# A change to a kernel

A Trainium2 kernel in raw Bass. Each change is traced through the code before it is run; then its result is given, and at the end why.

## The inputs

From the reference program:

~~~python
kernel_name = 'mk_recurrent_d2_jaxref_r8_415e50'
~~~

The reference program's inputs, by name, type and shape:

~~~text
L0_attn_x: float32 [8, 512, 128]
L0_attn_Wg: float32 [128, 128]
L0_attn_bg: float32 [128]
L0_attn_Wv: float32 [128, 128]
L0_attn_bv: float32 [128]
L0_attn_Wd: float32 [128, 128]
L0_attn_bd: float32 [128]
L0_ffn_macro_w: float32 [128, 4]
L0_ffn_micro_w: float32 [4, 128, 2]
L0_ffn_gate_w: float32 [8, 128, 256]
L0_ffn_up_w: float32 [8, 128, 256]
L0_ffn_down_w: float32 [8, 256, 128]
L1_attn_Wq: float32 [128, 128]
L1_attn_bq: float32 [128]
L1_attn_Wk: float32 [128, 128]
L1_attn_bk: float32 [128]
L1_attn_Wv: float32 [128, 128]
L1_attn_bv: float32 [128]
L1_attn_Wo: float32 [128, 128]
L1_attn_bo: float32 [128]
L1_ffn_gate_w: float32 [8, 128]
L1_ffn_w1: float32 [8, 128, 128]
L1_ffn_w2: float32 [8, 128, 128]
L1_ffn_w3: float32 [8, 128, 128]
L1_ffn_w1s: float32 [1, 128, 128]
L1_ffn_w2s: float32 [1, 128, 128]
L1_ffn_w3s: float32 [1, 128, 128]
~~~

## The kernel

This version passes the check below. Parts that the changes do not touch are left out, as marked.

~~~python
import math
from contextlib import ExitStack
import concourse.bass as bass
from concourse import mybir
ALU = mybir.AluOpType
ACT = mybir.ActivationFunctionType
AX_X = mybir.AxisListType.X
F32 = mybir.dt.float32
I32 = mybir.dt.int32
U32 = mybir.dt.uint32
F32R = mybir.dt.float32r
P = 128
SEQS = 8
TPS = 4
SEQ = TPS * P
TILES = SEQS * TPS
PARTS = 2
PSEQ = (3, 5)
PT = tuple(n * TPS for n in PSEQ)
P0 = (0, PT[0])
GROUPS = 4
EPG = 2
F0 = 256
FULL = PT[0] - GROUPS + 1
FT = TILES + GROUPS - 1
SORTED = FT
ROWS_AT = FULL
Y_FIRST = PT[0] + GROUPS
Y_TILES = (0, Y_FIRST, SORTED)
ZEROED = SORTED + SORTED % 2
STEPS = 11
ROW = P + EPG
HC = EPG * F0 // P
E1 = 8
TOPK1 = 2
PAIRS = E1 // 2
W13 = 2 * E1 * P
W13S = W13 + 2 * P
UNITS = E1 + 1
SLOTS = 2 * UNITS
GU0 = EPG * F0
D0 = HC * P
NR = GROUPS + GROUPS * EPG
T_GY = (23, 27)
T_TURN = 27
XN_BANKS = (6, 5, 4, 6, 5, 6, 5, 6)
PLACE_BANKS = (3, 7)
ON_DVE = (1, 2)
LATE = 2
TURN_AFTER = (2, 4)
WARM = 8
REC_BANKS = (SEQS - LATE) * (6,) + LATE * (5,)
BANKS = (0, 1, 7)
CHUNK = TPS // 2
SCORE_BANKS = (6, 6, 4, 4)
SCORES_AT = (0, 0, 2, 2)
MASKED_AT = (1, 1, 3, 3)
FIRST_SCORES_AT = (5, 5, 6, 6)
FIRST_MASKED_AT = (6, 6, 7, 7)
KEYS_AT, STATE_AT = 3, 6
FIRST_KEYS_AT, FIRST_STATE_AT = 7, 9
RING = 3
AHEAD = 2
LN_EPS = 1e-5
TOPK_EPS = 1e-9
ATT_EPS = 1e-6
MAGIC = float(1 << 23)
C_ID, C_LOWER, C_CAUSAL, C_ONES = (i * P for i in range(4))
C_FALL = C_CAUSAL + SEQ
C_TILE = C_FALL + E1
C_BEFORE = C_TILE + FT
CONSTS = C_BEFORE + E1 * E1
def gated_recurrent_moe_two_layers(
    nc, x, consts, router0, attn0_w, attn0_b, gate_up0, down0,
    attn1_w, attn1_b, wo1, bo1, w13, w2, out,
):
    ctx = ExitStack()
    with ctx:
        def sb(name, shape, dt=F32):
            return ctx.enter_context(nc.sbuf_tensor(name, shape, dt))
        def sem(name):
            return ctx.enter_context(nc.semaphore(name))
        sorted_rows = nc.dram_tensor("sorted_rows", [ZEROED * P, ROW], F32, kind="Internal").ap()
        sorted_y = nc.dram_tensor("sorted_y", [SORTED * P, P], F32, kind="Internal").ap()
        x_t = x.rearrange("b (t p) d -> b p t d", p=P)
        out_t = out.rearrange("b (t p) d -> b p t d", p=P)
        rows_t = sorted_rows.rearrange("(n p) c -> p n c", p=P)
        y_t = sorted_y.rearrange("(n p) c -> p n c", p=P)
        score_rows = nc.dram_tensor("score_rows", [2, TPS * E1, P], F32, kind="Internal").ap()
        ps = ctx.enter_context(nc.psum_tensor("ps", [P, 8, 512], F32))
# ... lines 91 to 105 left out
        w2s = sb("w2s", [P, (E1 + 1) * P])
# ... lines 107 to 179 left out
        state = sb("state", [P, P + 1])
        s1 = sb("s1", [P, TPS, P])
        gf = sb("gf", [P, SEQ])
        xc0_round = sb("xc0_round", [P, SEQ], F32R)
        xc0_rest = sb("xc0_rest", [P, SEQ], F32R)
        def in_one_place(earlier, last):
            def size(buffers):
                return sum(-(-4 * math.prod(shape[1:]) // 32) * 32 for _, shape, _ in buffers)
            short = max(map(size, earlier)) - size(last)
            if short > 0:
                last = last + [(last[0][0] + "_rest", [P, short // 4], F32)]
            old = []
            for buffers in earlier:
                with ExitStack() as place:
                    old += [place.enter_context(nc.sbuf_tensor(*b)) for b in buffers]
            new = [sb(*b) for b in last]
            return old + (new[:-1] if short > 0 else new)
        w0_raw, w0_rest = in_one_place([[("w0_raw", [P, GROUPS * 2 * GU0], F32)]], [("w0_rest", [P, GROUPS * 2 * GU0], F32R)])
        at, w0_round = in_one_place(
            [[("at", [P, TPS, SEQ], F32)]], [("w0_round", [P, GROUPS * 2 * GU0], F32R)])
        w13_raw, w13_rest = in_one_place([[("w13_raw", [P, W13S], F32)]], [("w13_rest", [P, W13S], F32R)])
        sg0, xc1_round, xc1_rest = in_one_place(
            [[("sg0", [P, 2, 512], F32)]], [("xc1_round", [P, SEQ], F32R), ("xc1_rest", [P, SEQ], F32R)])
        xc_round, xc_rest = (xc0_round, xc1_round), (xc0_rest, xc1_rest)
        td, scan, w13_round, of = in_one_place(
            [[("td", [P, 2, SEQ], F32), ("scan", [P, 2, SEQ], F32)]],
            [("w13_round", [P, W13S], F32R), ("of", [P, SEQ], F32)])
        h0, h0T, gu = in_one_place(
            [[("h0", [P, 2, 512], F32), ("h0T", [P, 2, 512], F32)]], [("gu", [P, RING, 2, SEQ], F32)])
        HALF_E = E1 // 2 * SEQ
        spread = ((sorted_sb[:, 0:Y_FIRST, :].rearrange("p n c -> p (n c)")[:, 0:HALF_E], w0_raw[:, 0:HALF_E]),
                  (w0_raw[:, HALF_E:2 * HALF_E], w0d[:, 0:HALF_E]))
        names = """dummy_set warm ident_in consts_in attn0_in attn1_in experts0_in down0_in experts1_in zeroed zero_tile pool_const
            chain vars rstd_at rstds normed_act normed_dve turned xnT_ready routed scored
            counted placed tot_out slots_ready group_ready bias0_ready bias1_ready
            rec_mm rec_act rec_keep rec_x rec_scan rec_turned rec_out fused fused_out
            w0_rounded w0_split f_turned f_xT f_xr f_gate f_up f_sg f_h f_hT f_hTs f_down f_y
            c_gy c_var c_rstd c_xn c_turned c_xT c_round c_rest w13_split c_q c_k c_relu c_expq c_qkT
            c_v c_lg c_lgm c_exp c_scores c_scoreT c_scoreT_out c_a c_at c_keys c_keys_out c_state c_state_out c_num c_s1
            m_gu m_free m_sg m_h m_y m_gf m_gfT m_of m_xo score_stored""".split()
        s = {n: sem(n) for n in names}
        x_in = [sem(f"x_in{q}") for q in range(SEQS)]
        sorted_in = [sem(f"sorted_in{h}") for h in range(PARTS)]
        y_stored = [sem(f"y_stored{h}") for h in range(PARTS)]
        spread_in = [sem(f"spread_in{i}") for i in range(2)]
        gathered = [sem(f"gathered{q}") for q in range(SEQS)]
        o_stored = sem("o_stored")
        def wait(eng, name, value):
            if not (isinstance(value, int) and value <= 0):
                eng.wait_ge(s[name] if isinstance(name, str) else name, value)
        scattered = [sem(f"scattered{h}") for h in range(PARTS)]
        def part_of(q):
            return 0 if q < PSEQ[0] else 1
        def normed_by(eng, q):
            if q in ON_DVE:
                eng.wait_ge(s["normed_dve"], ON_DVE.index(q) + 1)
            else:
                eng.wait_ge(s["normed_act"], q + 1 - sum(d < q for d in ON_DVE))
        def seq_of(tiles, q):
            return tiles[:, bass.ds(q * TPS, TPS), :]
        def tile_at(tiles, n):
            return tiles[:, bass.ds(n, 1), :].rearrange("p o c -> p (o c)")
        block = ctx.enter_context(nc.Block())
        @block.sync
        def _(sp):
            def load_x(q):
                sp.dma_start(xa[:, TPS * q:TPS * (q + 1), :], x_t[q]).then_inc(x_in[q], 16)
# ... lines 247 to 267 left out
            sp.dma_start(w13_raw[:, :], w13[:, 0:W13S]).then_inc(s["experts1_in"], 16)
            sp.dma_start(w2s[:, :], w2).then_inc(s["experts1_in"], 16)
            for h, n in enumerate((slice(0, FULL), slice(FULL, SORTED))):
                sp.wait_ge(scattered[h], 16 * PT[h])
                sp.dma_start(sorted_sb[:, n, :], rows_t[:, n, :]).then_inc(sorted_in[h], 16)
            def store_y(h):
                sp.wait_ge(s["f_y"], Y_TILES[h + 1])
                n = slice(Y_TILES[h], Y_TILES[h + 1])
                sp.dma_start(y_t[:, n, :], sorted_sb[:, n, 0:P]).then_inc(y_stored[h], 16)
            def store_scores(k):
                sp.wait_ge(s["c_scoreT_out"], k + 1)
                sp.dma_start(score_rows[k % 2], scoreT[:, :]).then_inc(s["score_stored"], 16)
                sp.wait_ge(s["score_stored"], 16 * (k + 1))
            def spread_scores(k, half):
                rows_of = score_rows[k % 2].rearrange("r p -> (r p)")[half * HALF_E:(half + 1) * HALF_E]
                sp.dma_start(spread[k % 2][half], rows_of.unsqueeze(0).broadcast_to([P, HALF_E])).then_inc(spread_in[half], 16)
            def store_out(j, part=slice(0, TPS)):
                sp.dma_start(out_t[j][:, part, :], xa[:, TPS * j + part.start:TPS * j + part.stop, :]).then_inc(o_stored, 16)
            store_y(0)
            store_scores(0)
# ... lines 288 to 292 left out
            for j in range(SEQS):
                if j > 0:
                    sp.wait_ge(s["m_xo"], j)
                    store_out(j - 1)
                if j + 1 < SEQS:
                    store_scores(j + 1)
                    if j > 0:
                        sp.wait_ge(s["m_free"], SLOTS * j)
                    spread_scores(j + 1, 0)
                    spread_scores(j + 1, 1)
            for i in range(2):
                sp.wait_ge(s["m_xo"], SEQS + i)
                store_out(SEQS - 1, slice(2 * i, 2 * i + 2))
            sp.wait_ge(o_stored, 16 * (SEQS + 1))
# ... lines 307 to 309 left out
        def _(pool):
# ... lines 311 to 317 left out
            for q in range(SEQS):
                pool.wait_ge(s["vars"], q + 1)
                part = slice(q * TPS, (q + 1) * TPS)
                pool.tensor_tensor(rstd[:, part], var[:, part], minus_half[:, :], ALU.pow).then_inc(s["rstd_at"], 1)
                pool.wait_ge(s["rstd_at"], q + 1)
                pool.tensor_tensor(nmr[:, part], nmr[:, part], rstd[:, part], ALU.mult).then_inc(s["rstds"], 1)
            pool.wait_ge(s["zeroed"], 16)
            def scatter(h):
                pool.wait_ge(s["slots_ready"], h + 1)
                for q in range(PSEQ[0]) if h == 0 else (SEQS - 1,):
                    normed_by(pool, q)
                for t in range(P0[h], P0[h] + PT[h]):
                    pool.indirect_dma_start(
                        sorted_rows, bass.IndirectOffsetOnAxis(ap=slot[:, t:t + 1], axis=0),
                        rows[:, t, :], None).then_inc(scattered[h], 16)
            scatter(0)
            scatter(1)
            def gather(b, part=slice(0, TPS)):
                pool.wait_ge(y_stored[part_of(b)], 16)
                for t in range(TPS * b + part.start, TPS * b + part.stop):
                    pool.indirect_dma_start(
                        ya[:, t, :], None, sorted_y[0:P * Y_TILES[part_of(b) + 1]],
                        bass.IndirectOffsetOnAxis(ap=slot[:, t:t + 1], axis=0)).then_inc(gathered[b], 16)
            def split_w13(p):
                c = slice(4 * P * p, min(4 * P * (p + 1), W13S))
                pool.tensor_copy(w13_round[:, c], w13_raw[:, c]).then_inc(s["w13_split"], 1)
                pool.wait_ge(s["w13_split"], 2 * p + 1)
                pool.tensor_tensor(w13_rest[:, c], w13_raw[:, c], w13_round[:, c].bitcast(F32),
                                   ALU.subtract).then_inc(s["w13_split"], 1)
            def scales(k):
                pool.wait_ge(s["c_var"], k + 1)
                wait(pool, "c_xn", k)
                pool.tensor_tensor(rstd1[:, :], var1[:, :], minus_half[:, 0:TPS], ALU.pow).then_inc(s["c_rstd"], 1)
                pool.wait_ge(s["c_rstd"], 2 * k + 1)
                pool.tensor_tensor(nmr1[:, :], nmr1[:, :], rstd1[:, :], ALU.mult).then_inc(s["c_rstd"], 1)
            def rest_of(k):
                pool.wait_ge(s["c_round"], k + 1)
                wait(pool, "m_gu", SLOTS * (k - 1))
                pool.tensor_tensor(xc_rest[k % 2][:, :], xn1T[:, :], xc_round[k % 2][:, :].bitcast(F32),
                                   ALU.subtract).then_inc(s["c_rest"], 1)
            def query_or_key(k, i):
                pool.wait_ge(s["c_expq"], k + 1)
                wait(pool, "c_a", TPS * k)
                wait(pool, ("c_num", "c_keys")[i], k)
                pool.tensor_tensor((qT, kT)[i][:, :], relu_qk[:, i, :], exp_qk[:, i, :], ALU.add).then_inc(s["c_qkT"], 1)
            def hidden1(j, e):
                pool.wait_ge(s["m_sg"], UNITS * j + e + 1)
                pool.wait_ge(s["m_free"], SLOTS * j + 2 * e + 2)
                pool.tensor_tensor(gu[:, e % RING, 1, :], gu[:, e % RING, 0, :], gu[:, e % RING, 1, :],
                                   ALU.mult).then_inc(s["m_h"], 1)
            def result1(j):
                pool.wait_ge(s["m_of"], j + 1)
                pool.tensor_tensor(seq_of(xa, j), of[:, :].rearrange("p (t d) -> p t d", d=P), seq_of(xa, j),
                                   ALU.add).then_inc(s["m_xo"], 1)
            pool.wait_ge(s["rec_turned"], SEQS)
            pool.wait_ge(s["rec_scan"], SEQS)
# ... lines 374 to 384 left out
            for j in range(SEQS):
                hidden1(j, 1)
                if 0 < j < SEQS - 1:
                    query_or_key(j + 1, 1)
                hidden1(j, 2)
                if j + 1 < SEQS:
                    rest_of(j + 1)
                hidden1(j, 3)
                if j + 2 < SEQS:
                    scales(j + 2)
                if j == 0:
                    query_or_key(1, 1)
                hidden1(j, 4)
                if 0 < j < SEQS - 1:
                    query_or_key(j + 1, 0)
                if j > 0:
                    result1(j - 1)
                hidden1(j, 5)
                if j < PSEQ[1]:
                    gather(PSEQ[0] + j, slice(0, 2))
                if j == 0:
                    query_or_key(1, 0)
                hidden1(j, 6)
                if j < PSEQ[1]:
                    gather(PSEQ[0] + j, slice(2, 4))
                hidden1(j, 7)
                hidden1(j, 8)
        @block.scalar
        def _(act):
            act.wait_ge(s["dummy_set"], 1)
            nc.scalar.activation(dummy[:, 1:2], dummy[:, 0:1], ACT.Silu).then_inc(s["warm"], 1)
            def normalise(q):
                act.wait_ge(s["rstds"], q + 1)
                for t in range(TPS * q, TPS * (q + 1)):
                    last = nc.scalar.activation(rows[:, t, 0:P], xa[:, t, :], ACT.Identity, bias=nmr[:, t:t + 1],
                                                scale=rstd[:, t:t + 1])
                last.then_inc(s["normed_act"], 1)
            def xnT_out(q):
                act.wait_ge(s["turned"], q + 1)
                nc.scalar.copy(xnT[:, q * SEQ:(q + 1) * SEQ], ps[:, XN_BANKS[q], :]).then_inc(s["xnT_ready"], 1)
            def router_tanh(h):
                act.wait_ge(s["routed"], sum(PSEQ[:h + 1]))
                wait(act, "counted", h)
                nc.scalar.activation(th_r[:, 0:PT[h], :], ps[:, 7, 0:PT[h] * NR].rearrange("p (t r) -> p t r", r=NR),
                                     ACT.Tanh, scale=0.5).then_inc(s["scored"], 1)
            def rec_tanh(q):
                par = q % 2
                act.wait_ge(s["rec_mm"], q + 1)
                wait(act, "rec_scan", q - 1)
                nc.scalar.activation(td[:, par, :], ps[:, 3 * par + 2, :], ACT.Tanh, bias=a0bh[:, 2:3],
                                     scale=0.5).then_inc(s["rec_keep"], 1)
# ... lines 436 to 441 left out
            def rec_out(q):
                act.wait_ge(s["rec_turned"], q + 1)
                nc.scalar.copy(seq_of(sT, q), ps[:, REC_BANKS[q], :].rearrange("p (t d) -> p t d", d=P)).then_inc(s["rec_out"], 1)
            def round_w0(g):
                c = slice(2 * GU0 * g, 2 * GU0 * (g + 1))
                nc.scalar.copy(w0_round[:, c], w0_raw[:, c]).then_inc(s["w0_rounded"], 1)
            act.wait_ge(s["pool_const"], 5)
# ... lines 449 to 479 left out
            def sxT_out(n, par):
                act.wait_ge(s["f_turned"], n + 1)
                nc.scalar.copy(sx_round[:, par, :], ps[:, 7, 0:P]).then_inc(s["f_xT"], 1)
            def gate_silu(n, par):
                act.wait_ge(s["f_gate"], n + 1)
                wait(act, "f_h", n - 1)
                nc.scalar.activation(sg0[:, par, :], ps[:, par, :], ACT.Silu).then_inc(s["f_sg"], 1)
            def h0T_late(n):
                act.wait_ge(s["f_hT"], n + 1)
                nc.scalar.copy(h0T[:, n % 2, :], ps[:, 4, :]).then_inc(s["f_hTs"], 1)
            def result_late(n):
                act.wait_ge(s["f_down"], n + 1)
                nc.scalar.copy(sorted_sb[:, n, 0:P], ps[:, 6, 0:P]).then_inc(s["f_y"], 1)
            def late_slot(n):
                gate_silu(n, n % 2)
                if n + 1 < SORTED:
                    sxT_out(n + 1, 1 - n % 2)
                if n > 0:
                    h0T_late(n - 1)
                if n > 1:
                    result_late(n - 2)
            def gy_silu(k):
                act.wait_ge(gathered[k], 16 * TPS)
                wait(act, "c_var", k)
                nc.scalar.activation(gy[:, :].rearrange("p (t d) -> p t d", d=P), seq_of(ya, k), ACT.Silu).then_inc(s["c_gy"], 1)
            def normalised(k):
                act.wait_ge(s["c_rstd"], 2 * (k + 1))
                wait(act, "c_turned", k)
                for t in range(TPS):
                    last = nc.scalar.activation(xn1[:, t, :], xa[:, TPS * k + t, :], ACT.Identity, bias=nmr1[:, t:t + 1],
                                                scale=rstd1[:, t:t + 1])
                last.then_inc(s["c_xn"], 1)
            def xn1T_out(k, bank):
                act.wait_ge(s["c_turned"], k + 1)
                wait(act, "c_k", k)
                wait(act, "c_rest", k)
                nc.scalar.copy(xn1T[:, :], ps[:, bank, :]).then_inc(s["c_xT"], 1)
            def round_of(k):
                act.wait_ge(s["c_xT"], k + 1)
                wait(act, "m_gu", SLOTS * (k - 1))
                nc.scalar.copy(xc_round[k % 2][:, :], xn1T[:, :]).then_inc(s["c_round"], 1)
            def relu(k, i, bank):
                act.wait_ge(s[("c_q", "c_k")[i]], k + 1)
                wait(act, "c_qkT", 2 * k)
                nc.scalar.activation(relu_qk[:, i, :], ps[:, bank, :], ACT.Relu, bias=a1b[:, i:i + 1])
                nc.scalar.activation(exp_qk[:, i, :], ps[:, bank, :], ACT.Relu, bias=a1bn[:, i:i + 1],
                                     scale=-1.0).then_inc(s["c_relu"], 1)
            def softmax_exp(k):
                act.wait_ge(s["c_lgm"], k + 1)
                nc.scalar.activation(e1[:, :, :], lg[:, :, :], ACT.Exp).then_inc(s["c_exp"], 1)
            def feature_exp(k):
                act.wait_ge(s["c_relu"], 2 * (k + 1))
                nc.scalar.activation(exp_qk[:, :, :], exp_qk[:, :, :], ACT.Exp, scale=-1.0).then_inc(s["c_expq"], 1)
            def scoreT_out(k, bank):
                act.wait_ge(s["c_scoreT"], k + 1)
                wait(act, "score_stored", 16 * k)
                nc.scalar.copy(scoreT[:, :], ps[0:TPS * E1, bank, 0:P]).then_inc(s["c_scoreT_out"], 1)
            def keys_out(j):
                act.wait_ge(s["c_keys"], j + 1)
                wait(act, "c_state", j)
                nc.scalar.copy(key_rows[:, :, :], ps[:, 5, 0:CHUNK * P].rearrange("p (t d) -> p t d", d=P)).then_inc(s["c_keys_out"], 1)
            def state_out(j):
                act.wait_ge(s["c_state"], j + 1)
                wait(act, "c_num", j)
                nc.scalar.copy(state[:, :], ps[:, 5, 0:P + 1]).then_inc(s["c_state_out"], 1)
            def unit_silu(j, e):
                if e == 0:
                    act.wait_ge(s["m_gu"], SLOTS * j + 1)
                    wait(act, "m_h", E1 * (j - 1) + 6)
                    nc.scalar.activation(gu[:, 0, 0, :], ps[:, BANKS[0], :], ACT.Silu).then_inc(s["m_sg"], 1)
                else:
                    act.wait_ge(s["m_free"], SLOTS * j + 2 * e + 1)
                    nc.scalar.activation(gu[:, e % RING, 0, :], gu[:, e % RING, 0, :], ACT.Silu).then_inc(s["m_sg"], 1)
            def final_silu(j):
                act.wait_ge(s["m_y"], UNITS * (j + 1))
                wait(act, "m_gfT", j)
                nc.scalar.activation(gf[:, :], ps[:, 3, :], ACT.Silu).then_inc(s["m_gf"], 1)
            sxT_out(0, 0)
            rec_tanh(SEQS - 1)
# ... lines 559 to 588 left out
            for j in range(SEQS):
                k = j + 1
                for u in range(SLOTS):
                    if u == 0:
                        unit_silu(j, 0)
                    if u == 11 and k + 1 < SEQS:
                        normalised(k + 1)
                    if u % 2 and u > 2:
                        unit_silu(j, u // 2)
                    if u == (KEYS_AT if j > 0 else FIRST_KEYS_AT):
                        keys_out(j)
                    if u == (STATE_AT if j > 0 else FIRST_STATE_AT):
                        state_out(j)
                    if u == 4 and j > 0:
                        final_silu(j - 1)
                    if j == 0:
# ... lines 605 to 609 left out
                            relu(1, 1, 5)
                        if u == 6:
                            softmax_exp(1)
                            feature_exp(1)
                        if u == 12:
                            scoreT_out(1, 4)
                    if u == 1 and 0 < j < SEQS - 1:
                        softmax_exp(k)
                        feature_exp(k)
                    if u == (1 if j == 0 else 5) and k < SEQS:
                        round_of(k)
                    if u == 1 and j == 0:
                        feature_exp(0)
                    if u == 6 and 0 < j < SEQS - 1:
                        scoreT_out(k, 2)
                    if k + 1 < SEQS:
                        if u == 3:
                            gy_silu(k + 1)
                        if u == 14:
                            xn1T_out(k + 1, 6)
                        if u == 16:
                            relu(k + 1, 0, 6)
                        if u == 17:
                            relu(k + 1, 1, 5)
            act.wait_ge(s["m_y"], UNITS * SEQS)
            act.wait_ge(s["m_gfT"], SEQS - 1)
            for i in range(2):
                c = slice(i * 2 * P, (i + 1) * 2 * P)
                nc.scalar.activation(gf[:, c], ps[:, 3, c], ACT.Silu).then_inc(s["m_gf"], 1)
        @block.tensor
        def _(pe):
            pe.wait_ge(s["zero_tile"], 1)
            def turn_xn(q):
                normed_by(pe, q)
                if q >= 3:
                    pe.wait_ge(s["xnT_ready"], q - 1)
                for t in range(TPS):
                    last = pe.transpose(ps[:, XN_BANKS[q], t * P:(t + 1) * P], rows[:, TPS * q + t, 0:P], ident)
                last.then_inc(s["turned"], 1)
            def route(q):
                h = part_of(q)
                pe.wait_ge(s["xnT_ready"], q + 1)
                wait(pe, "scored", h)
                for t in range(TPS * q, TPS * (q + 1)):
                    c = (t - P0[h]) * NR
                    last = pe.matmul(ps[:, 7, c:c + NR], xnT[:, t * P:(t + 1) * P], r0[:, :], start=True, stop=True)
                last.then_inc(s["routed"], 1)
            def place(h):
                pe.wait_ge(s["counted"], h + 1)
                if h == 0:
                    pe.wait_ge(s["consts_in"], 16)
                pe.wait_ge(s["scored"], h + 1)
                pe.matmul(ps[:, PLACE_BANKS[h], 0:GROUPS], lower, cum[:, :, PT[h] - 1], start=True, stop=True)
                pe.matmul(ps[:, PLACE_BANKS[h], GROUPS:2 * GROUPS], ones, cum[:, :, PT[h] - 1], start=True, stop=True).then_inc(s["placed"], 1)
            def rec_project(q):
                par = q % 2
                wait(pe, "rec_act", q - 1)
                for i in (2, 0, 1):
                    last = pe.matmul(ps[:, 3 * par + i, :], a0w[:, i * P:(i + 1) * P],
                                     xnT[:, q * SEQ:(q + 1) * SEQ], start=True, stop=True)
                last.then_inc(s["rec_mm"], 1)
            def rec_turn(q):
                pe.wait_ge(s["rec_scan"], q + 1)
                wait(pe, "rec_out", q)
                for t in range(TPS):
                    last = pe.transpose(ps[:, REC_BANKS[q], t * P:(t + 1) * P], scan[:, q % 2, t * P:(t + 1) * P], ident)
                last.then_inc(s["rec_turned"], 1)
            def fuse_weights():
                pe.wait_ge(s["attn1_in"], 16 * 4)
                pe.wait_ge(s["bias1_ready"], 1)
                pe.wait_ge(s["tot_out"], PARTS)
                pe.matmul(ps[:, 7, 0:P], a1w[:, 2 * P:3 * P], wo[:, :], start=True, stop=True)
                pe.matmul(ps[:, 7, P:2 * P], bv_cols[:, :], wo[:, :], start=True, stop=True).then_inc(s["fused"], 1)
            for i in range(WARM):
                pe.matmul(ps[:, 0, 0:2 * ROW], zero_rows[:, 0:P], zero_rows[:, :], start=True, stop=True)
# ... lines 685 to 716 left out
            def group_of(reg):
                return pe.snap(reg, min_val=0, max_val=(GROUPS - 1) * D0)
            def in_parts(bank, par, c):
                pe.matmul(bank, sx_round[:, par, :], w0_round[:, c], start=True, stop=False)
                pe.matmul(bank, sx_rest[:, par, :], w0_round[:, c], start=False, stop=False)
                return pe.matmul(bank, sx_round[:, par, :], w0_rest[:, c], start=False, stop=True)
            def gate(n, par):
                g = group_of(at_hand[par])
                pe.wait_ge(s["f_xr"], n + 1)
                in_parts(ps[:, par, :], par, bass.ds(g * (2 * GU0 // D0), GU0)).then_inc(s["f_gate"], 1)
            def up(n, par):
                g = group_of(at_hand[par])
                in_parts(ps[:, 2 + par, :], par, bass.ds(g * (2 * GU0 // D0) + GU0, GU0)).then_inc(s["f_up"], 1)
            def down(n, par):
                g = group_of(behind[par])
                pe.wait_ge(s["f_hTs"], n + 1)
                wait(pe, "f_y", n)
                for c in range(HC):
                    last = pe.matmul(ps[:, 6, 0:P], h0T[:, par, c * P:(c + 1) * P],
                                     w0d[:, bass.ds(g + c * P, P)], start=(c == 0), stop=(c == HC - 1))
                last.then_inc(s["f_down"], 1)
            def turn_rows_late(n):
                pe.transpose(ps[:, 7, 0:P], sorted_sb[:, n, 0:P], ident).then_inc(s["f_turned"], 1)
            def turn_h0_late(n):
                pe.wait_ge(s["f_h"], n + 1)
                for c in range(HC):
                    last = pe.transpose(ps[:, 4, c * P:(c + 1) * P], h0[:, n % 2, c * P:(c + 1) * P], ident)
                last.then_inc(s["f_hT"], 1)
            def late_slot(n):
# ... lines 746 to 755 left out
                if n > 0:
                    turn_h0_late(n - 1)
            def turn_xn1(k, bank):
                pe.wait_ge(s["c_xn"], k + 1)
                for t in range(TPS):
                    last = pe.transpose(ps[:, bank, t * P:(t + 1) * P], xn1[:, t, :], ident)
                last.then_inc(s["c_turned"], 1)
            def values(k, pair, bank):
                pe.wait_ge(s["c_xT"], k + 1)
                for t in (2 * pair, 2 * pair + 1):
                    o = (t % 2) * (P + E1)
                    last = pe.matmul(ps[:, bank, o:o + P + E1], xn1T[:, t * P:(t + 1) * P], vg_w[:, :], start=True, stop=True)
                last.then_inc(s["c_v"], 1)
            def query(k, bank):
                pe.wait_ge(s["c_xT"], k + 1)
                pe.matmul(ps[:, bank, :], a1w[:, 0:P], xn1T[:, :], start=True, stop=True).then_inc(s["c_q"], 1)
            def key(k, bank):
                pe.matmul(ps[:, bank, :], a1w[:, P:2 * P], xn1T[:, :], start=True, stop=True).then_inc(s["c_k"], 1)
            def turn_scores(k, bank):
                pe.wait_ge(s["c_scores"], k + 1)
                pe.transpose(ps[0:TPS * E1, bank, 0:P], score[:, :, :].rearrange("p e t -> p (e t)"),
                             ident).then_inc(s["c_scoreT"], 1)
            def scores(j, sr):
                stop = (sr // CHUNK + 1) * CHUNK * P
                o = sr % CHUNK * CHUNK * P
                pe.matmul(ps[:, SCORE_BANKS[sr], o:o + stop - sr * P], kT[:, sr * P:(sr + 1) * P], qT[:, sr * P:stop],
                          start=True, stop=True).then_inc(s["c_a"], 1)
            def turn_keys(j):
                if j + 1 < SEQS:
                    pe.wait_ge(s["c_relu"], 2 * (j + 2))
                for t in range(CHUNK):
                    last = pe.transpose(ps[:, 5, t * P:(t + 1) * P], kT[:, t * P:(t + 1) * P], ident)
                last.then_inc(s["c_keys"], 1)
            def sum_state(j):
                pe.wait_ge(s["c_keys_out"], j + 1)
                for t in range(CHUNK):
                    last = pe.matmul(ps[:, 5, 0:P + 1], key_rows[:, t, :], vo[:, j % 2, t, :], start=(t == 0), stop=(t == CHUNK - 1))
                last.then_inc(s["c_state"], 1)
            def attend(j):
                pe.wait_ge(s["c_at"], TPS * (j + 1))
                if 0 < j < SEQS - 1:
                    pe.wait_ge(s["c_scoreT_out"], j + 2)
                pe.wait_ge(s["c_state_out"], j + 1)
                for c in range(TPS):
                    o = (c % CHUNK) * (P + 1)
                    to, first = ps[:, (2, 5)[c // CHUNK], o:o + P + 1], c // CHUNK * CHUNK
                    if first > 0:
                        pe.matmul(to, qT[:, c * P:(c + 1) * P], state[:, :], start=True, stop=False)
                    for sr in range(first, c + 1):
                        last = pe.matmul(to, at[:, sr, c * P:(c + 1) * P], vo[:, j % 2, sr, :],
                                         start=(sr == 0), stop=(sr == c))
                last.then_inc(s["c_num"], 1)
            def gate_up(j, u):
                e, part = divmod(u, 2)
                n = SLOTS * j + u
                if u == 0:
                    pe.wait_ge(s["c_rest"], j + 1)
                c = W13 + part * P if e == 0 else 4 * P * ((e - 1) // 2) + 2 * P * part + P * ((e - 1) % 2)
                c = slice(c, c + P)
                wait(pe, "m_free", n - RING + 1)
                bank = ps[:, BANKS[u % RING], :]
                par = j % 2
                pe.matmul(bank, w13_round[:, c], xc_round[par][:, :], start=True, stop=False)
                pe.matmul(bank, w13_round[:, c], xc_rest[par][:, :], start=False, stop=False)
                pe.matmul(bank, w13_rest[:, c], xc_round[par][:, :], start=False, stop=True).then_inc(s["m_gu"], 1)
            def unit_down(j, e):
                if e == 0:
                    wait(pe, "m_gf", j)
                    pe.wait_ge(s["m_free"], SLOTS * j + 2)
                else:
                    pe.wait_ge(s["m_h"], E1 * j + e)
                w = (e + E1) % UNITS
                pe.matmul(ps[:, 3, :], w2s[:, w * P:(w + 1) * P], gu[:, e % RING, 1, :],
                          start=(e == 0), stop=(e == E1)).then_inc(s["m_y"], 1)
            def turn_result(j, part=slice(0, TPS), bank=4):
                for t in range(part.start, part.stop):
                    last = pe.transpose(ps[:, bank, t * P:(t + 1) * P], gf[:, t * P:(t + 1) * P], ident)
                last.then_inc(s["m_gfT"], 1)
            pe.wait_ge(s["group_ready"], 1)
            pe.reg_load(at_hand[0], group[0:1, 0:1])
            pe.wait_ge(s["fused_out"], 1)
            pe.wait_ge(sorted_in[0], 16)
            turn_rows_late(0)
            rec_project(SEQS - 1)
            pe.wait_ge(s["rec_act"], SEQS - 1)
            pe.wait_ge(s["w0_split"], GROUPS)
            gate(0, 0)
            up(0, 0)
            rec_turn(SEQS - LATE - 1)
            pe.reg_mov(behind[0], at_hand[0])
            pe.reg_load(at_hand[1], group[0:1, 1:2])
            pe.wait_ge(s["f_xr"], 1)
            turn_rows_late(1)
            for n in range(1, SORTED):
                if n == FULL - 1:
                    pe.wait_ge(s["group_ready"], PARTS)
                    pe.wait_ge(sorted_in[1], 16)
# ... lines 853 to 887 left out
            for j in range(SEQS):
                k = j + 1
                for u in range(SLOTS):
# ... lines 891 to 907 left out
                    for sr in range(TPS):
                        if u == (SCORES_AT if j > 0 else FIRST_SCORES_AT)[sr]:
                            if sr == 0:
                                pe.wait_ge(s["c_qkT"], 2 * (j + 1))
                                wait(pe, "c_at", TPS * j)
                                if j < SEQS - 1:
                                    pe.wait_ge(s["c_lg"], 2 * k + 2)
                                if 0 < j < SEQS - 1:
                                    pe.wait_ge(s["c_relu"], 2 * k + 1)
                            scores(j, sr)
                    if u == (KEYS_AT if j > 0 else FIRST_KEYS_AT) - 1:
                        turn_keys(j)
                    if u == (STATE_AT if j > 0 else FIRST_STATE_AT) - 1:
                        sum_state(j)
                    if u == 5 and 0 < j < SEQS - 1:
                        turn_scores(k, 2)
                    if u == 7 and j > 0:
                        pe.wait_ge(s["m_gf"], j)
                        pe.wait_ge(s["c_at"], TPS * (j + 1))
                        turn_result(j - 1)
                    if u == (8 if j > 0 else 10):
                        attend(j)
                    if u == 11 and j == 0:
                        turn_scores(1, 4)
                    if k + 1 < SEQS:
                        if u == 13:
                            turn_xn1(k + 1, 6)
                        if u == 14:
                            if j == 0:
                                pe.wait_ge(s["c_scoreT_out"], 2)
                            else:
                                pe.wait_ge(s["m_of"], j)
                            values(k + 1, 0, 4)
                            pe.wait_ge(s["c_s1"], j + 1)
                            values(k + 1, 1, 2)
                        if u == 15:
                            query(k + 1, 6)
                        if u == 16:
                            key(k + 1, 5)
            unit_down(SEQS - 1, E1 - 1)
            unit_down(SEQS - 1, E1)
            for i in range(2):
                pe.wait_ge(s["m_gf"], SEQS + i)
                turn_result(SEQS - 1, slice(2 * i, 2 * i + 2), (4, 6)[i])
        @block.vector
        def _(dve):
            chain = [0]
            def link(ins):
                chain[0] += 1
                ins.then_inc(s["chain"], 1)
                dve.wait_ge(s["chain"], chain[0])
            nc.vector.memset(dummy[:, :], 0.0).then_inc(s["dummy_set"], 1)
            def stats(q):
                tiles = range(TPS * q, TPS * (q + 1))
                dve.wait_ge(x_in[q], 16)
                for t in tiles:
                    last = nc.vector.bn_stats(st[:, t, :], xa[:, t, :])
                link(last)
                for t in tiles:
                    last = nc.vector.bn_aggr(mv[:, t, :], st[:, t, :])
                link(last)
                nc.vector.tensor_scalar(nmr[:, tiles.start:tiles.stop], mv[:, tiles.start:tiles.stop, 0], -1.0, None, ALU.mult)
                nc.vector.tensor_scalar(var[:, tiles.start:tiles.stop], mv[:, tiles.start:tiles.stop, 1], LN_EPS, None,
                                        ALU.add).then_inc(s["vars"], 1)
            def groups(h):
                n = PT[h]
                to_groups = [P, n, GROUPS]
                sc, oh, macro = sc_r[:, 0:n, :], ohg[:, 0:n, :], sc_r[:, 0:n, 0:GROUPS]
# ... lines 976 to 1005 left out
            def counts(h):
                dve.wait_ge(s["placed"], h + 1)
                nc.vector.tensor_copy(tot[:, :], ps[:, PLACE_BANKS[h], 0:2 * GROUPS]).then_inc(s["tot_out"], 1)
                dve.wait_ge(s["tot_out"], h + 1)
# ... lines 1010 to 1022 left out
            def left_over():
                link(nc.vector.scalar_tensor_tensor(left[:, :], ntile[:, :], -float(P), total, ALU.mult, ALU.add))
                nc.vector.tensor_scalar(limit[:, :], group_no, full_tiles, float(P), ALU.add, ALU.mult)
                nc.vector.tensor_copy(steps[:, 0:GROUPS], ends[:, :])
                link(nc.vector.tensor_scalar(steps[:, GROUPS:2 * GROUPS], group_no, full_tiles, 1.0, ALU.add, ALU.add))
                link(nc.vector.tensor_tensor(mixed[:, :], limit[:, :], left[:, :], ALU.add))
                link(nc.vector.tensor_scalar(limit[:, :], limit[:, :], float(P), None, ALU.add))
# ... lines 1030 to 1062 left out
            def rec_value(q):
                par = q % 2
                dve.wait_ge(s["rec_act"], q + 1)
                nc.vector.scalar_tensor_tensor(tg[:, par, :], tg[:, par, :], 1.0, tv[:, par, :],
                                               ALU.add, ALU.mult).then_inc(s["rec_x"], 1)
            def rec_scan(q):
                par = q % 2
                dve.wait_ge(s["rec_x"], q + 1)
                dve.wait_ge(s["rec_keep"], 2 * q + 2)
                wait(dve, "rec_turned", q - 1)
                nc.vector.tensor_tensor_scan(scan[:, par, :], td[:, par, :], tg[:, par, :], 0.0,
                                             ALU.mult, ALU.add).then_inc(s["rec_scan"], 1)
            def rest_of_w0(g):
                dve.wait_ge(s["w0_rounded"], g + 1)
                c = slice(2 * GU0 * g, 2 * GU0 * (g + 1))
                nc.vector.tensor_tensor(w0_rest[:, c], w0_raw[:, c], w0_round[:, c].bitcast(F32),
                                        ALU.subtract).then_inc(s["w0_split"], 1)
            def normalise(q):
                dve.wait_ge(s["rstds"], q + 1)
                for t in range(TPS * q, TPS * (q + 1)):
                    last = nc.vector.tensor_scalar(rows[:, t, 0:P], xa[:, t, :], rstd[:, t:t + 1], nmr[:, t:t + 1],
                                                   ALU.mult, ALU.add)
                last.then_inc(s["normed_dve"], 1)
# ... lines 1086 to 1130 left out
            def rest_of_rows(n, par):
                dve.wait_ge(s["f_xT"], n + 1)
                nc.vector.tensor_tensor(sx_rest[:, par, :], ps[:, 7, 0:P], sx_round[:, par, :].bitcast(F32),
                                        ALU.subtract).then_inc(s["f_xr"], 1)
# ... lines 1135 to 1144 left out
            def late_slot(n):
                par = n % 2
                if n + 1 < SORTED:
                    rest_of_rows(n + 1, 1 - par)
                hidden_late(n)
            g3 = gy[:, :].rearrange("p (t d) -> p t d", d=P)
            def gated(k):
                dve.wait_ge(s["c_gy"], k + 1)
                link(nc.vector.tensor_tensor(g3, g3, seq_of(sT, k), ALU.mult))
            def added(k):
                link(nc.vector.scalar_tensor_tensor(seq_of(xa, k), g3, 0.5, seq_of(xa, k), ALU.mult, ALU.add))
            def stats1(k):
                for t in range(TPS):
                    last = nc.vector.bn_stats(st1[:, t, :], xa[:, TPS * k + t, :])
                link(last)
            def variances(k):
                wait(dve, "c_xn", k)
                for t in range(TPS):
                    last = nc.vector.bn_aggr(mv1[:, t, :], st1[:, t, :])
                link(last)
                nc.vector.tensor_scalar(nmr1[:, :], mv1[:, :, 0], -1.0, None, ALU.mult)
                nc.vector.tensor_scalar(var1[:, :], mv1[:, :, 1], LN_EPS, None, ALU.add).then_inc(s["c_var"], 1)
            def values_out(k, pair, bank):
                dve.wait_ge(s["c_v"], 2 * k + pair + 1)
                wait(dve, "c_num", k - 1)
                wait(dve, "c_exp", k)
                two = ps[:, bank, 0:2 * (P + E1)].rearrange("p (t c) -> p t c", c=P + E1)
                nc.vector.tensor_tensor(vo[:, k % 2, 2 * pair:2 * pair + 2, 0:P], two[:, :, 0:P],
                                        bv_wo[:, :].unsqueeze(1).broadcast_to([P, 2, P]), ALU.add)
                nc.vector.tensor_copy(lg[:, 2 * pair:2 * pair + 2, :], two[:, :, P:P + E1]).then_inc(s["c_lg"], 1)
            def below_max(k):
                dve.wait_ge(s["c_lg"], 2 * (k + 1))
                link(nc.vector.tensor_reduce(rm[:, :], lg[:, :, :], AX_X, ALU.max))
                nc.vector.tensor_tensor(lg[:, :, :], lg[:, :, :], rm[:, :].unsqueeze(2).broadcast_to([P, TPS, E1]),
                                        ALU.subtract).then_inc(s["c_lgm"], 1)
# ... lines 1180 to 1225 left out
            def masked(j, sr):
                dve.wait_ge(s["c_a"], TPS * j + (sr // CHUNK + 1) * CHUNK)
                wait(dve, "c_num", j)
                w = (CHUNK - sr % CHUNK) * P
                o = sr % CHUNK * CHUNK * P
                nc.vector.tensor_tensor(at[:, sr, sr * P:sr * P + w], ps[:, SCORE_BANKS[sr], o:o + w],
                                        cst[:, C_CAUSAL:C_CAUSAL + w], ALU.mult).then_inc(s["c_at"], 1)
            def attention(j):
                dve.wait_ge(s["c_num"], j + 1)
                for i in range(2):
                    last = nc.vector.tensor_scalar(den[:, 2 * i:2 * i + 2],
                                                   ps[:, (2, 5)[i], 0:2 * (P + 1)].rearrange("p (t c) -> p t c", c=P + 1)[:, :, P],
                                                   ATT_EPS, None, ALU.add)
                link(last)
                link(nc.vector.reciprocal(den[:, :], den[:, :]))
            def attended(j, half):
                for c in (2 * half, 2 * half + 1):
                    o = (c % 2) * (P + 1)
                    last = nc.vector.scalar_tensor_tensor(s1[:, c, :], ps[:, (2, 5)[c // 2], o:o + P], den[:, c:c + 1], bo[:, :],
                                                          ALU.mult, ALU.add)
                if half:
                    last.then_inc(s["c_s1"], 1)
            def shared_hidden(j):
                dve.wait_ge(s["m_sg"], UNITS * j + 1)
                dve.wait_ge(s["m_gu"], SLOTS * j + 2)
                wait(dve, "m_y", UNITS * (j - 1) + 7)
                nc.vector.tensor_tensor(gu[:, 0, 1, :], gu[:, 0, 0, :], ps[:, BANKS[1], :], ALU.mult).then_inc(s["m_free"], 2)
            def scaled(j, u):
                e, part = divmod(u, 2)
                dve.wait_ge(s["m_gu"], SLOTS * j + u + 1)
                if part:
                    wait(dve, "m_y", UNITS * j + e - RING + 1)
                elif e != RING:
                    wait(dve, "m_h", E1 * j + e - RING if e > RING else E1 * (j - 1) + e + 6)
                if u in (2, E1 + 2):
                    dve.wait_ge(spread_in[u // (E1 + 2)], 16 * (j + 1))
                c = (e - 1) % (E1 // 2) * SEQ
                nc.vector.tensor_tensor(gu[:, e % RING, part, :], ps[:, BANKS[u % RING], :],
                                        spread[j % 2][(e - 1) // (E1 // 2)][:, c:c + SEQ], ALU.mult).then_inc(s["m_free"], 1)
            def final(j, i=None):
                c = slice(0, SEQ) if i is None else slice(2 * P * i, 2 * P * (i + 1))
                dve.wait_ge(s["m_gfT"], j + 1 + (i or 0))
                dve.wait_ge(s["c_s1"], j + 1)
                wait(dve, "m_xo", j)
                return nc.vector.tensor_tensor(of[:, c], ps[:, 6 if i else 4, c], s1[:, :, :].rearrange("p t d -> p (t d)")[:, c], ALU.mult)
            for j in range(SEQS):
                k = j + 1
                for u in range(SLOTS):
                    for sr in range(TPS):
                        if u == (MASKED_AT if j > 0 else FIRST_MASKED_AT)[sr]:
                            masked(j, sr)
                    if u == 1:
                        shared_hidden(j)
                    if u >= 2:
                        scaled(j, u)
                    if j == 0:
                        if u == 3:
                            values_out(1, 0, 5)
                        if u == 4:
                            values_out(1, 1, 6)
                            below_max(1)
                        if u == 7:
                            ranks(1)
                        if u == 8:
                            scored(1)
                    elif u == 1 and k < SEQS:
                        ranks(k)
                    elif u == 3 and k < SEQS:
                        scored(k)
                    if u == 8 and j > 0:
                        final(j - 1).then_inc(s["m_of"], 1)
                    late = 0 if j > 0 else 1
                    if u == 9 + late:
                        attention(j)
                    if u in (10 + late, 11 + late):
                        attended(j, u - 10 - late)
                    if k + 1 < SEQS:
                        if u == 4:
# ... lines 1304 to 1315 left out
            for i in range(2):
                link(final(SEQS - 1, i))
                c = slice(2 * P * i, 2 * P * (i + 1))
                tiles = xa[:, TPS * (SEQS - 1) + 2 * i:TPS * (SEQS - 1) + 2 * i + 2, :]
                nc.vector.tensor_tensor(tiles, of[:, c].rearrange("p (t d) -> p t d", d=P), tiles,
                                        ALU.add).then_inc(s["m_xo"], 1)
def kernel(**inputs):
    import numpy as np
# ... lines 1324 to 1336 left out
    def columns(*names):
        return np.stack([f[n] for n in names], axis=1)
# ... lines 1339 to 1346 left out
    arrays = {
# ... lines 1348 to 1357 left out
        "bo1": np.tile(f["L1_attn_bo"], (P, 1)),
# ... lines 1359 to 1363 left out
    for name, a in arrays.items():
        a = np.ascontiguousarray(a)
        named[f"in_{name}"] = a
        args.append(nc.dram_tensor(f"in_{name}", a.shape, mb.dt.from_np(a.dtype), kind="ExternalInput").ap())
    args.append(nc.dram_tensor("out_x", arrays["x"].shape, mb.dt.from_np(arrays["x"].dtype), kind="ExternalOutput").ap())
# ... lines 1369 to 1372 left out
~~~

## The check

Each version is built for the chip and then run in the instruction-level simulator with its race detector on. The run must end, and the outputs must be finite and agree with the reference within bounds. A version can fail by a data race, a semaphore race, a deadlock, NaN or inf, wrong values, a read of memory that it has not written, or a refusal by the build. The simulator fills memory that was never written with NaN and refuses most reads of bytes that still belong to an earlier tile. The race detector takes semaphore waits and drains, with what follows from them, as order. Queue order serves between TensorE's matmuls and transposes, except in the row-tile case below; on another engine it does not order a compute instruction's write after an earlier compute instruction's read, whatever the distance. It also counts as data races, when nothing orders them, two engines on one PSUM bank and 32-partition quadrant, reads included; two matmuls from different row tiles of one tiling mode into one bank and quadrant; and two Pool instructions in which different Q7 cores both read or both write the same 16 partitions, the cores being counted from each operand's start partition. A wait on an engine's compute instruction covers its earlier compute instructions. Most reads of SBUF or PSUM bytes last written under another tensor's name are refused, padding included.

## Change 1, to the kernel above

~~~diff
--- before.py
+++ after.py
@@ -61,6 +61,7 @@
 FIRST_KEYS_AT, FIRST_STATE_AT = 7, 9
 RING = 3
 AHEAD = 2
+HALVES = (slice(0, SEQ // 2), slice(SEQ // 2, SEQ))
 LN_EPS = 1e-5
 TOPK_EPS = 1e-9
 ATT_EPS = 1e-6
@@ -216,7 +217,7 @@
             w0_rounded w0_split f_turned f_xT f_xr f_gate f_up f_sg f_h f_hT f_hTs f_down f_y
             c_gy c_var c_rstd c_xn c_turned c_xT c_round c_rest w13_split c_q c_k c_relu c_expq c_qkT
             c_v c_lg c_lgm c_exp c_scores c_scoreT c_scoreT_out c_a c_at c_keys c_keys_out c_state c_state_out c_num c_s1
-            m_gu m_free m_sg m_h m_y m_gf m_gfT m_of m_xo score_stored""".split()
+            m_gu m_free m_sg m_gs m_h m_h_last m_y m_gf m_gfT m_of m_xo score_stored""".split()
         s = {n: sem(n) for n in names}
         x_in = [sem(f"x_in{q}") for q in range(SEQS)]
         sorted_in = [sem(f"sorted_in{h}") for h in range(PARTS)]
@@ -408,7 +409,8 @@
                 if j < PSEQ[1]:
                     gather(PSEQ[0] + j, slice(2, 4))
                 hidden1(j, 7)
-                hidden1(j, 8)
+                if j < SEQS - 1:
+                    hidden1(j, 8)
         @block.scalar
         def _(act):
             act.wait_ge(s["dummy_set"], 1)
@@ -631,11 +633,10 @@
                             relu(k + 1, 0, 6)
                         if u == 17:
                             relu(k + 1, 1, 5)
-            act.wait_ge(s["m_y"], UNITS * SEQS)
             act.wait_ge(s["m_gfT"], SEQS - 1)
-            for i in range(2):
-                c = slice(i * 2 * P, (i + 1) * 2 * P)
-                nc.scalar.activation(gf[:, c], ps[:, 3, c], ACT.Silu).then_inc(s["m_gf"], 1)
+            for i, c in enumerate(HALVES):
+                act.wait_ge(s["m_y"], UNITS * SEQS + i)
+                nc.scalar.activation(gf[:, c], ps[:, (3, 6)[i], c], ACT.Silu).then_inc(s["m_gf"], 1)
         @block.tensor
         def _(pe):
             pe.wait_ge(s["zero_tile"], 1)
@@ -813,11 +814,15 @@
                 c = W13 + part * P if e == 0 else 4 * P * ((e - 1) // 2) + 2 * P * part + P * ((e - 1) % 2)
                 c = slice(c, c + P)
                 wait(pe, "m_free", n - RING + 1)
-                bank = ps[:, BANKS[u % RING], :]
                 par = j % 2
-                pe.matmul(bank, w13_round[:, c], xc_round[par][:, :], start=True, stop=False)
-                pe.matmul(bank, w13_round[:, c], xc_rest[par][:, :], start=False, stop=False)
-                pe.matmul(bank, w13_rest[:, c], xc_round[par][:, :], start=False, stop=True).then_inc(s["m_gu"], 1)
+                last = n == SLOTS * SEQS - 1
+                if last:
+                    pe.wait_ge(s["c_s1"], SEQS)
+                for i, part in enumerate(HALVES if last else (slice(0, SEQ),)):
+                    bank = ps[:, (BANKS[u % RING], 2)[i], part]
+                    pe.matmul(bank, w13_round[:, c], xc_round[par][:, part], start=True, stop=False)
+                    pe.matmul(bank, w13_round[:, c], xc_rest[par][:, part], start=False, stop=False)
+                    pe.matmul(bank, w13_rest[:, c], xc_round[par][:, part], start=False, stop=True).then_inc(s["m_gu"], 1)
             def unit_down(j, e):
                 if e == 0:
                     wait(pe, "m_gf", j)
@@ -825,6 +830,13 @@
                 else:
                     pe.wait_ge(s["m_h"], E1 * j + e)
                 w = (e + E1) % UNITS
+                if j == SEQS - 1:
+                    wait(pe, "c_at", TPS * j + CHUNK)
+                    for i, c in enumerate(HALVES):
+                        last = pe.matmul(ps[:, (3, 6)[i], c], w2s[:, w * P:(w + 1) * P], gu[:, e % RING, 1, c],
+                                         start=(e == 0), stop=False)
+                    last.then_inc(s["m_y"], 1)
+                    return
                 pe.matmul(ps[:, 3, :], w2s[:, w * P:(w + 1) * P], gu[:, e % RING, 1, :],
                           start=(e == 0), stop=(e == E1)).then_inc(s["m_y"], 1)
             def turn_result(j, part=slice(0, TPS), bank=4):
@@ -945,10 +957,12 @@
                         if u == 16:
                             key(k + 1, 5)
             unit_down(SEQS - 1, E1 - 1)
-            unit_down(SEQS - 1, E1)
+            for i, c in enumerate(HALVES):
+                pe.wait_ge(s["m_h_last"], i + 1)
+                pe.matmul(ps[:, (3, 6)[i], c], w2s[:, (E1 - 1) * P:E1 * P], gu[:, E1 % RING, 1, c], start=False, stop=True).then_inc(s["m_y"], 1)
             for i in range(2):
                 pe.wait_ge(s["m_gf"], SEQS + i)
-                turn_result(SEQS - 1, slice(2 * i, 2 * i + 2), (4, 6)[i])
+                turn_result(SEQS - 1, slice(2 * i, 2 * i + 2), (4, 5)[i])
         @block.vector
         def _(dve):
             chain = [0]
@@ -1262,12 +1276,24 @@
                 c = (e - 1) % (E1 // 2) * SEQ
                 nc.vector.tensor_tensor(gu[:, e % RING, part, :], ps[:, BANKS[u % RING], :],
                                         spread[j % 2][(e - 1) // (E1 // 2)][:, c:c + SEQ], ALU.mult).then_inc(s["m_free"], 1)
+            def last_hidden(j):
+                e, u = E1, SLOTS - 1
+                dve.wait_ge(s["m_sg"], UNITS * (j + 1))
+                c = (e - 1) % (E1 // 2) * SEQ
+                nc.vector.tensor_tensor(gu[:, e % RING, 0, :], gu[:, e % RING, 0, :],
+                                        spread[j % 2][(e - 1) // (E1 // 2)][:, c:c + SEQ], ALU.mult).then_inc(s["m_gs"], 1)
+                dve.wait_ge(s["m_gs"], 1)
+                wait(dve, "m_y", UNITS * j + e - RING + 1)
+                for i, c in enumerate(HALVES):
+                    dve.wait_ge(s["m_gu"], SLOTS * j + u + 1 + i)
+                    nc.vector.tensor_tensor(gu[:, e % RING, 1, c], gu[:, e % RING, 0, c], ps[:, (BANKS[u % RING], 2)[i], c],
+                                            ALU.mult).then_inc(s["m_h_last"], 1)
             def final(j, i=None):
                 c = slice(0, SEQ) if i is None else slice(2 * P * i, 2 * P * (i + 1))
                 dve.wait_ge(s["m_gfT"], j + 1 + (i or 0))
                 dve.wait_ge(s["c_s1"], j + 1)
                 wait(dve, "m_xo", j)
-                return nc.vector.tensor_tensor(of[:, c], ps[:, 6 if i else 4, c], s1[:, :, :].rearrange("p t d -> p (t d)")[:, c], ALU.mult)
+                return nc.vector.tensor_tensor(of[:, c], ps[:, 5 if i else 4, c], s1[:, :, :].rearrange("p t d -> p (t d)")[:, c], ALU.mult)
             for j in range(SEQS):
                 k = j + 1
                 for u in range(SLOTS):
@@ -1276,7 +1302,9 @@
                             masked(j, sr)
                     if u == 1:
                         shared_hidden(j)
-                    if u >= 2:
+                    if j == SEQS - 1 and u == SLOTS - 1:
+                        last_hidden(j)
+                    elif u >= 2:
                         scaled(j, u)
                     if j == 0:
                         if u == 3:
~~~

### Trace

1. Hunks in order.
- `HALVES` is added: slices 0:256 and 256:512.
- Semaphores `m_gs` and `m_h_last` are added.
- Pool: `hidden1(j, 8)` now runs only for j < 7.
- Scalar tail: silu half 0 reads bank 3 and half 1 reads bank 6, with waits on `m_y` 72 and 73.
- `gate_up`: for n = 143, two column halves go to banks 7 and 2, with two `m_gu` increments and a wait on `c_s1` 8.
- `unit_down`: for j = 7, the halves go to banks 3 and 6, with a wait on `c_at` 30.
- PE tail: the last unit is done in halves behind `m_h_last`, and the second `turn_result` goes to bank 5 instead of 6.
- Vector: `last_hidden` replaces `scaled(7, 17)`, and `final` half 1 reads bank 5.

2. Does the split `gate_up` compute the right columns? `c` is formed from the integer `part` before the loop rebinds `part` to a slice, and the loop never changes `c`. For u = 17, e = 8 and part = 1, so c starts at 4P·3 + 2P + P = 15P, as before. Each half takes `xc_round[par][:, part]` and `xc_rest[par][:, part]`, 256 F32R columns, into the same columns of its bank. Half 0 goes to bank BANKS[2] = 7, half 1 to bank 2. Each bank holds one group that opens with `start=True`, so the bank-wide clearing of written-bits (PSUM page of the Trainium skill) meets no second open group.

3. Are banks 7 and 2 free then? Bank 7 was last filled by n = 140. The wait is `m_free` ≥ 143 − 3 + 1 = 141. After `scaled(7, 14)` the count is 126 + 2 + 13 = 141, so that read is over. Bank 2 holds attention sums of j = 7, read by `attention(7)` and `attended(7, 0)`. `c_s1` rises once per j, at `attended(j, 1)`, which comes later on the vector queue; value 8 is therefore the j = 7 one, and a wait on it covers the earlier reads. `turn_scores(k, 2)` needs j < 7 and `values(k + 1, 1, 2)` needs j ≤ 5, so nobody else enters bank 2.

4. Can the `c_s1` wait block for ever? It needs `attend(7)` at PE u = 8 and the vector work of u = 9 to 11. The placing of `gate_up` calls is in left-out lines. `AHEAD = 2` suggests at most a small lead. Vector u = 11 needs `m_gu` only to 138, far before n = 143. No cycle shows in the printed lines.

5. `m_gu` counting: half 0 brings it to 144, half 1 to 145. `last_hidden` waits for 126 + 17 + 1 + i, that is 144 and 145. Only PE increments it, and the printed waits elsewhere ask for smaller values. The count matches.

6. `m_free` now ends at 143. Who asked for 144? `hidden1(7, 8)` waits for 126 + 18 = 144, and it is exactly the call removed. `unit_silu(7, 8)` asks for 126 + 17 = 143, met by `scaled(7, 16)`. Sync asks for at most 18·6. Nothing printed is stranded.

7. `last_hidden` ordering. It waits `m_sg` ≥ 72; units 0 to 8 of j = 7 give 63 + 9 = 72, so silu on `gu[:, 2, 0, :]` is over. The scalar engine reaches that at u = 17 after 143, which the vector queue has already given at u = 16, so no mutual wait arises. The in-place scaling increments `m_gs`, and the vector engine waits for 1 before reading the result: the same-engine read-after-write has its semaphore.

8. Does `gu[:, 2, 1, :]` still have readers? Unit 5 used it last. The wait `m_y` ≥ 63 + 8 − 3 + 1 = 69 equals six units of j = 7 (0 to 5) at one increment each. The j = 7 branch of `unit_down` increments only on its second matmul, so one per unit stays true. The Pool write of unit 5 lies before it, since PE waited on `m_h`.

9. Values: formerly silu(s·g) times (s·u). Now the slot-0 half holds silu(s·g), is multiplied by s, then by u. The `spread[1][1][:, 1536:2048]` slice is the one `scaled` used for e = 8, and its `spread_in` wait was passed at u = 10. The product agrees apart from rounding. Each vector instruction has at most one PSUM input.

10. Bank 6 under `unit_down(7, 0)`. Its earlier users are `scores(7, 0)` and `scores(7, 1)`, read by `masked(7, 0)` and `masked(7, 1)`. `c_at` reaches 28 + 2 = 30 after exactly those; sr 2 and 3 use bank 4. `m_free` ≥ 128 comes from `shared_hidden(7)`, which stands behind those masked calls on the vector queue, so the new wait adds no dependence that could deadlock. `turn_xn1`, `query` and `relu(…, 6)` stop at j = 5, and `scores(6, …)` was consumed before.

11. Accumulation in banks 3 and 6: e = 0 opens each with `start=True`, and e = 1 to 7 have `start=False`. Does anything else open a group in bank 6 in between? The old bank-6 transpose moved to 5, and scores are over, so no. Bank 3 was read by `final_silu(6)`; `unit_down(7, 0)` waits `m_gf` ≥ 7, which is that silu.

12. Tail: `m_h` ends at 56 + 7 = 63, and `unit_down(7, 7)` waits for 63. The weight for e = 8 is w = 16 mod 9 = 7, the printed `(E1 - 1) * P` slice. `m_h_last` 1 and 2 gate columns 0:256 and 256:512 of `gu[:, 2, 1]`, disjoint from what the vector engine is still writing. `m_y` is 71 after unit 7, then 72 and 73, as the scalar engine waits. Silu half 0 reads bank 3 while PE writes bank 6: different banks, so no collision.

13. Transposes: `m_gf` 8 and 9 release banks 4 and 5; `m_gfT` 8 and 9 release `final`, which reads 4 and 5 to match. Was bank 5 free? `attended(7, 1)` read it, and PE has waited `c_s1` 8. `state_out(7)` was awaited in `attend(7)`. Bank 4: the masked reads and `final(6)` precede `last_hidden` on the vector queue, whose `m_h_last` PE waited on. While the scalar engine reads bank 6, the vector engine reads 4 and PE writes 5: no shared bank.

14. `of` and `xa`: `final(7)` waits `m_xo` ≥ 7, from `result1(6)` on Pool after `hidden1(7, 4)`. Dropping `hidden1(7, 8)` takes away no wait this needs, since nothing follows it on Pool. The two vector increments then follow at 8 and 9, as sync expects. `gf` is overwritten only after `m_gfT` ≥ 7, the transposes of j = 6.

15. Weighing: every moved access has a counted wait. The riskiest is the half written into bank 2 by `gate_up`, closed by `pe.wait_ge(s["c_s1"], SEQS)`; next is bank 6 as accumulator, closed by the `c_at` 30 wait. The residual doubt is the unprinted placing of `gate_up` and `unit_down`. The forecast is a pass.

Verdict before the run: it passes the check (chance of passing: 92 in 100).

### Result

The version passed the check.

## Why change 1 passed

A near version failed with a data race:

~~~text
PsumBankConflict: PSUM bank conflict (core 0): DVE READ(ps) and the earlier PE WRITE(ps) both use PSUM bank 7, partitions 0-31, and nothing orders them: the earlier instruction is PE instruction #1407 and engine DVE is only synchronized with PE instructions through #1404.
Prior Instruction I-5320 :  PE Matmult out=[dt.float32@ps_set+3840:[[4096, 128], [1, 256]]] in=[dt.float32r@xc1_round_set+256:[[512, 128], [1, 256]], dt.float32r@w13_rest_set+1920:[[2304, 128], [1, 128]]] start_tensor_calc=False stop_tensor_calc=True tile_size=(128, 128) tile_position=(0, 0)  update:S[m_gu]++1
[cut]
~~~

From that version to this one:

~~~diff
--- before.py
+++ after.py
@@ -637,5 +637,5 @@
             for i, c in enumerate(HALVES):
                 act.wait_ge(s["m_y"], UNITS * SEQS + i)
-                nc.scalar.activation(gf[:, c], ps[:, 3, c], ACT.Silu).then_inc(s["m_gf"], 1)
+                nc.scalar.activation(gf[:, c], ps[:, (3, 6)[i], c], ACT.Silu).then_inc(s["m_gf"], 1)
         @block.tensor
         def _(pe):
@@ -816,6 +816,9 @@
                 wait(pe, "m_free", n - RING + 1)
                 par = j % 2
-                for part in HALVES if n == SLOTS * SEQS - 1 else (slice(0, SEQ),):
-                    bank = ps[:, BANKS[u % RING], part]
+                last = n == SLOTS * SEQS - 1
+                if last:
+                    pe.wait_ge(s["c_s1"], SEQS)
+                for i, part in enumerate(HALVES if last else (slice(0, SEQ),)):
+                    bank = ps[:, (BANKS[u % RING], 2)[i], part]
                     pe.matmul(bank, w13_round[:, c], xc_round[par][:, part], start=True, stop=False)
                     pe.matmul(bank, w13_round[:, c], xc_rest[par][:, part], start=False, stop=False)
@@ -828,4 +831,11 @@
                     pe.wait_ge(s["m_h"], E1 * j + e)
                 w = (e + E1) % UNITS
+                if j == SEQS - 1:
+                    wait(pe, "c_at", TPS * j + CHUNK)
+                    for i, c in enumerate(HALVES):
+                        last = pe.matmul(ps[:, (3, 6)[i], c], w2s[:, w * P:(w + 1) * P], gu[:, e % RING, 1, c],
+                                         start=(e == 0), stop=False)
+                    last.then_inc(s["m_y"], 1)
+                    return
                 pe.matmul(ps[:, 3, :], w2s[:, w * P:(w + 1) * P], gu[:, e % RING, 1, :],
                           start=(e == 0), stop=(e == E1)).then_inc(s["m_y"], 1)
@@ -950,8 +960,8 @@
             for i, c in enumerate(HALVES):
                 pe.wait_ge(s["m_h_last"], i + 1)
-                pe.matmul(ps[:, 3, c], w2s[:, (E1 - 1) * P:E1 * P], gu[:, E1 % RING, 1, c], start=False, stop=True).then_inc(s["m_y"], 1)
+                pe.matmul(ps[:, (3, 6)[i], c], w2s[:, (E1 - 1) * P:E1 * P], gu[:, E1 % RING, 1, c], start=False, stop=True).then_inc(s["m_y"], 1)
             for i in range(2):
                 pe.wait_ge(s["m_gf"], SEQS + i)
-                turn_result(SEQS - 1, slice(2 * i, 2 * i + 2), (4, 6)[i])
+                turn_result(SEQS - 1, slice(2 * i, 2 * i + 2), (4, 5)[i])
         @block.vector
         def _(dve):
@@ -1277,5 +1287,5 @@
                 for i, c in enumerate(HALVES):
                     dve.wait_ge(s["m_gu"], SLOTS * j + u + 1 + i)
-                    nc.vector.tensor_tensor(gu[:, e % RING, 1, c], gu[:, e % RING, 0, c], ps[:, BANKS[u % RING], c],
+                    nc.vector.tensor_tensor(gu[:, e % RING, 1, c], gu[:, e % RING, 0, c], ps[:, (BANKS[u % RING], 2)[i], c],
                                             ALU.mult).then_inc(s["m_h_last"], 1)
             def final(j, i=None):
@@ -1284,5 +1294,5 @@
                 dve.wait_ge(s["c_s1"], j + 1)
                 wait(dve, "m_xo", j)
-                return nc.vector.tensor_tensor(of[:, c], ps[:, 6 if i else 4, c], s1[:, :, :].rearrange("p t d -> p (t d)")[:, c], ALU.mult)
+                return nc.vector.tensor_tensor(of[:, c], ps[:, 5 if i else 4, c], s1[:, :, :].rearrange("p t d -> p (t d)")[:, c], ALU.mult)
             for j in range(SEQS):
                 k = j + 1
~~~

The delicate place is the last gate/up unit, n = 143. It signals `m_gu` after its first half, so Vector reads that half while TensorE still writes the second.

The near version put both halves in bank 7. Its message shows this. The PE write at `ps_set+3840` is 7·512 + 256, the second half of bank 7. Its weights start at 1920, which is 15·128. It is PE instruction #1407, and DVE is synchronised only through #1404, three matmuls earlier. Disjoint columns do not help: the check's rule, also on the PSUM page of the Trainium skill, goes by bank and 32-partition quadrant.

This version sends half 1 elsewhere through `bank = ps[:, (BANKS[u % RING], 2)[i], part]`, and Vector reads it from the same pair of banks. `pe.wait_ge(s["c_s1"], SEQS)` orders the write into bank 2 after the attention reads there.

The near version's tail has the same shape in bank 3: ScalarE reads half 0 after `m_y` 72 while TensorE may write half 1. That would likely be refused too (not run). Here half 1 accumulates in bank 6 behind `wait(pe, "c_at", TPS * j + CHUNK)`. The second transpose uses bank 5, which `final` reads.

On a chip. No chip run of this version is shown, and a pass in the simulator leaves that open.

The trace in hindsight. The forecast was right. Steps 2 and 3 decided it: halves in banks 7 and 2, with `c_s1` 8 covering bank 2's earlier readers. Steps 10 to 12 did the same for banks 3 and 6.

Step 13 is false in "While the scalar engine reads bank 6, the vector engine reads 4 and PE writes 5". TensorE waits for `m_gf` 9, the end of that bank-6 read, before it writes bank 5. During the read it can only write bank 4, after `m_gf` 8. The banks stay disjoint, so the conclusion stands.

Step 4 rested on left-out lines and a guess from `AHEAD = 2`. The pass settles, in the simulator, that neither the `c_s1` nor the `c_at` wait deadlocks.

To carry over. When a PSUM result is split into halves so that another engine can start on the first, check that the halves lie in different banks, since disjoint columns of one bank still conflict. Then check that each newly used bank has a wait covering its earlier readers.
